# A change to a kernel

A Trainium2 kernel in raw Bass. Each change is traced through the code before it is run; then its result is given, and at the end why.

## The inputs

From the reference program:

~~~python
kernel_name = 'mk_flamingo_gated_d2_seqx_r8_2a051a'
~~~

The reference program's inputs, by name, type and shape:

~~~text
x: float32 [64, 128, 128]
ctx_1024: float32 [64, 77, 128]
mask_BxS2_bf1: bool [64, 77]
g_xattn: float32 [2]
g_ffn: float32 [2]
L0_xattn_Wq: float32 [128, 1024]
L0_xattn_Wk: float32 [128, 1024]
L0_xattn_Wv: float32 [128, 1024]
L0_xattn_Wo: float32 [1024, 128]
L0_xattn_bo: float32 [128]
L0_ffn_W_in: float32 [128, 512]
L0_ffn_b_in: float32 [512]
L0_ffn_W_out: float32 [512, 128]
L0_ffn_b_out: float32 [128]
L1_xattn_Wq: float32 [1024, 128]
L1_xattn_Wkv: float32 [2048, 128]
L1_xattn_Wout: float32 [128, 1024]
L1_xattn_b_out: float32 [128]
L1_ffn_W_fc: float32 [512, 128]
L1_ffn_W_proj: float32 [128, 512]
~~~

## The kernel

This version passes the check below. Parts that the changes do not touch are left out, as marked.

~~~python
from contextlib import ExitStack
import concourse.bass as bass
import concourse.mybir as mybir
F32 = mybir.dt.float32
F32R = mybir.dt.float32r
BF16 = mybir.dt.bfloat16
U8 = mybir.dt.uint8
ALU = mybir.AluOpType
ACT = mybir.ActivationFunctionType
X_AXIS = mybir.AxisListType.X
BATCH, QUERIES, KEYS, CH = 64, 128, 77, 128
HEADS, HEAD_DIM, FF = 16, 64, 512
INNER = HEADS * HEAD_DIM
GROUP = 4
GROUPS = BATCH // GROUP
PAIR = 2 * GROUP
HK = HEADS * KEYS
CHUNKS = -(-HK // 128)
LAST = HK - 128 * (CHUNKS - 1)
KEYCOLS = GROUP * KEYS
KEYPAD = KEYS + 1
UNITS = [(0, 6), (6, 12), (12, 16)]
BANKS3 = [(0, 4), (4, 8), (8, CHUNKS)]
FC = FF // 128
INNER_CHUNKS = INNER // 128
EPS = 1e-5
ROUND = 1.5 * 2.0 ** 23
MASKED = 2.0 ** 100
STEPS, BETA, THRESHOLD = 5, 0.9, 1.0
def wait(engine, sem, value):
    if not isinstance(value, int) or value > 0:
        engine.wait_ge(sem, value)
def settle(engine, p):
    engine.wait_ge(p["const"], 4)
def wait_alone(engine, p, sem, value):
    if not isinstance(value, int):
        value = engine.snap(value)
        engine.wait_ge(p["const"], 4)
    wait(engine, sem, value)
def carry(nc, p):
    nc.vector.memset(p["tick"][:, :], 0.0)
def columns(n0, n1):
    return 128 * n0, min(128 * n1, HK)
def fold_weights(nc, ctx, p, layer, w):
    names = ["q", "k", "v", "o"]
    turn = [n for n in names if n in w["turn"]]
    with ExitStack() as tmp:
        raw = {n: tmp.enter_context(nc.sbuf_tensor(f"w_raw_{n}{layer}", [128, INNER], F32)) for n in names}
        hd = {n: (tmp.enter_context(nc.sbuf_tensor(f"w_hd_{n}{layer}", [128, INNER_CHUNKS, 128], F32))[:, :, :]
                  if n in turn else raw[n][:, :].rearrange("p (j c) -> p j c", c=CH)) for n in names}
        gcol = tmp.enter_context(nc.sbuf_tensor(f"gcol{layer}", [128, 1], F32))
        borow = tmp.enter_context(nc.sbuf_tensor(f"borow{layer}", [128, CH], F32))
        banks = [tmp.enter_context(nc.psum_tensor(f"fold_bank{layer}_{i}", [128, 4, 128], F32)) for i in range(4)]
        sem = {n: tmp.enter_context(nc.semaphore(f"{n}_{layer}")) for n in
               ("w_q", "w_k", "w_v", "w_o", "gate_in", "bias_in", "turned", "turned_out", "folded", "hi_done",
                "lo_done", "gate_done")}
        block = tmp.enter_context(nc.Block())
        @block.sync
        def _(sp):
            for n in names:
                src = w[n] if n in turn else w[n].rearrange("(j p) c -> p j c", p=128)
                dst = raw[n][:, :] if n in turn else hd[n]
                sp.dma_start(dst, src).then_inc(sem["w_" + n], 16)
            if layer == 0:
                for c in range(4):
                    n = BATCH // 4
                    sp.dma_start(p["X"][:, n * c:n * c + n, :],
                                 w["x"][n * c:n * c + n].rearrange("b q d -> q b d")).then_inc(p["x_in"][c], 16)
        @block.gpsimd
        def _(pool):
            if layer == 0:
                nc.gpsimd.memset(p["ident"][:, :], 0.0).then_inc(p["const"], 1)
                nc.gpsimd.memset(p["identb"][:, :], 0.0).then_inc(p["const"], 1)
                nc.gpsimd.memset(p["half"][:, :], -0.5)
                nc.gpsimd.memset(p["ones"][:, :], 1.0)
                nc.gpsimd.memset(p["onesb"][:, :], 1.0)
                pool.wait_ge(p["const"], 2)
                for m in (p["ident"], p["identb"]):
                    nc.gpsimd.affine_select(out=m[:, :], in_=m[:, :], compare_op=ALU.not_equal, fill=1.0, base=0,
                                            pattern=[[-1, 128]], channel_multiplier=1).then_inc(p["const"], 1)
        @block.tensor
        def _(pe):
            pe.wait_ge(p["const"], 4)
            bank = 0
            for n in turn:
                pe.wait_ge(sem["w_" + n], 16)
                for half in range(2):
# ... lines 88 to 144 left out
def attention(nc, p, layer, ctx_dram, mask_dram):
    stats_after = layer == 0
    with ExitStack() as s:
        def sb(name, shape, dt=F32):
            return s.enter_context(nc.sbuf_tensor(f"{name}_{layer}", shape, dt))
        def ps(name, shape):
            return s.enter_context(nc.psum_tensor(f"{name}_{layer}", shape, F32))
        def sem(name):
            return s.enter_context(nc.semaphore(f"{name}_{layer}"))
        C = sb("C", [KEYPAD, 2, GROUP, CH])
        Chi = sb("Chi", [128, 2, KEYCOLS], F32R)
        Clo = sb("Clo", [128, 2, KEYCOLS], F32R)
        G = sb("G", [128, 2, GROUP, HEADS, KEYS])
        VT = sb("VT", [128, 2, GROUP, HK])
        V = sb("V", [128, CHUNKS, CH])
        E = [sb(f"E{i}", [128, HEADS, KEYS]) for i in range(2)]
        PT = sb("PT", [128, CHUNKS, QUERIES])
        XN = sb("XN", [128, GROUP, CH])
        XT = sb("XT", [128, 2, GROUP, QUERIES])
        BN = sb("BN", [128, GROUP, 6])
        MV = sb("MV", [128, GROUP, 2])
        MV2 = sb("MV2", [128, GROUP, 2])
        VE = sb("VE", [128, GROUP])
        RS = sb("RS", [128, GROUP])
        MX = sb("MX", [128, HEADS])
        SM = sb("SM", [128, HEADS])
        RC = sb("RC", [128, 2, HEADS])
        if layer == 1:
            M8 = sb("M8", [1, 2, KEYCOLS], U8)
            MB = sb("MB", [1, 2, KEYCOLS], BF16)
# ... lines 175 to 189 left out
        block = s.enter_context(nc.Block())
        def run(engine, slot):
            for k in range(PAIR):
                slot(k, k)
            with engine.Fori(1, BATCH // PAIR - 1) as i:
                for k in range(PAIR):
                    slot(i * PAIR + k, k)
            for k in range(PAIR):
                slot(BATCH - PAIR + k, k)
            slot(BATCH, 0)
        def later(t, n):
            return not isinstance(t, int) or t + n < BATCH
        def earlier(t, n):
            return not isinstance(t, int) or t - n >= 0
        @block.sync
        def _(sp):
            sp.wait_ge(padded, 2)
            def load(g, half, seen):
                src = ctx_dram[bass.ds(g * GROUP, GROUP)].rearrange("b k d -> k b d")
                settle(sp, p)
                wait(sp, ct_turned, seen)
                sp.dma_start(C[0:KEYS, half, :, :], src).then_inc(c_in[half], 16)
                if layer == 1:
                    settle(sp, p)
                    wait(sp, bias_ready, seen)
                    sp.dma_start(M8[0:1, half, :], mask_dram[0:1, bass.ds(g * KEYCOLS, KEYCOLS)]
                                 ).then_inc(m_in[half], 16)
# ... lines 217 to 222 left out
        def _(pe):
            def turn_context(g, half, landed):
                pe.wait_ge(c_in[half], landed)
                for b in range(GROUP):
                    last = nc.tensor.transpose(pO[:, b * KEYPAD:(b + 1) * KEYPAD], C[0:KEYPAD, half, b, :],
                                               p["ident"][0:KEYPAD, 0:KEYPAD])
                last.then_inc(ct_turned, 1)
            def turn_x(g):
                pe.wait_ge(xn_done, g + 1)
                for b in range(GROUP):
                    last = nc.tensor.transpose(pO[:, b * 128:b * 128 + 128], XN[:, b, :], p["ident"][:, :])
                last.then_inc(xt_turned, 1)
            def make(n, half, head, values):
                wait(pe, made_out, n)
                hi, lo = (p["Bhi"], p["Blo"]) if values else (p["Ahi"], p["Alo"])
                for i in range(2):
                    out = pP[:, i, 0:KEYCOLS]
                    nc.tensor.matmul(out, hi[:, head + i, :], Chi[:, half, :], start=True, stop=False)
                    nc.tensor.matmul(out, lo[:, head + i, :], Chi[:, half, :], start=False, stop=False)
                    last = nc.tensor.matmul(out, hi[:, head + i, :], Clo[:, half, :], start=False, stop=True)
                last.then_inc(made, 1)
# ... lines 244 to 253 left out
            def slot(t, k):
                half, b, g = k // GROUP, k % GROUP, (k // GROUP if isinstance(t, int) and t < PAIR else None)
                cur, prev = later(t, 0), earlier(t, 1)
                group = (t - b) // GROUP if isinstance(t, int) else (t - k) // GROUP + half
                nxt = cur and later(t, GROUP - b)
                made_before = 4 * GROUP + t * 4
                def pair(j):
                    if nxt:
                        if b == 0 and j == 0:
                            pe.wait_ge(chi_out, group + 2)
                            pe.wait_ge(clo_out, group + 2)
                        make(made_before + j, 1 - half, 4 * b + 2 * (j % 2), j >= 2)
                def scores(u):
                    if not cur:
                        return
                    if u == 0 and b == 0:
# ... lines 270 to 274 left out
                    if layer == 1:
                        if u == 0 and b == 0:
                            pe.wait_ge(bias_ready, group + 1)
                        bias = MB[0:1, half, b * KEYS:(b + 1) * KEYS].unsqueeze(1).to_broadcast(
                            [1, h1 - h0, KEYS])
                        nc.tensor.matmul(out, p["onesb"][0:1, :], bias, start=True, stop=False)
                    nc.tensor.matmul(out, XT[:, half, b, :], G[:, half, b, h0:h1, :].rearrange("p h k -> p (h k)"),
                                     start=layer == 0, stop=True).then_inc(score_ready, 1)
                prev_half, prev_b = ((k - 1) % PAIR) // GROUP, (k - 1) % GROUP
                def turn_values(n):
                    if not prev:
                        return
                    c0, c1 = BANKS3[n]
# ... lines 288 to 298 left out
                def turn_probs(n):
                    if not prev:
                        return
                    c0, c1 = BANKS3[n]
# ... lines 303 to 314 left out
                def weigh(n):
                    if not prev:
                        return
                    c0, c1 = BANKS3[n]
# ... lines 319 to 359 left out
        def _(act):
            def context_hi(g, half):
                act.wait_ge(ct_turned, g + 1)
                nc.scalar.activation(Chi[:, half, :].rearrange("p (b k) -> p b k", k=KEYS),
                                     pO[:, 0:GROUP * KEYPAD].rearrange("p (b k) -> p b k", k=KEYPAD)[:, :, 0:KEYS],
                                     ACT.Copy).then_inc(chi_out, 1)
            def x_out(g, half):
                act.wait_ge(xt_turned, g + 1)
                nc.scalar.activation(XT[:, half, :, :].rearrange("p b q -> p (b q)"), pO[:, :],
                                     ACT.Copy).then_inc(xt_out, 1)
            def make_out(n, half, head, values):
                act.wait_ge(made, n + 1)
                dst = VT[:, half, :, :].rearrange("p b (h k) -> p b h k", k=KEYS) if values else G[:, half]
                nc.scalar.activation(dst[:, :, head:head + 2, :].rearrange("p b h k -> p h b k"),
                                     pP[:, :, 0:KEYCOLS].rearrange("p h (b k) -> p h b k", k=KEYS),
                                     ACT.Copy).then_inc(made_out, 1)
# ... lines 376 to 380 left out
            def slot(t, k):
                half, b = k // GROUP, k % GROUP
                cur, prev = later(t, 0), earlier(t, 1)
                group = (t - b) // GROUP if isinstance(t, int) else (t - k) // GROUP + half
                nxt = cur and later(t, GROUP - b)
                def pair_out(j):
                    if nxt:
                        if b == 0 and j == 0:
                            wait(act, score_ready, t * 3)
                        if b == 0 and j == 2:
                            wait(act, v_turned, t * 3)
                        make_out(4 * GROUP + t * 4 + j, 1 - half, 4 * b + 2 * (j % 2), j >= 2)
                def exps(u):
                    if cur:
                        h0, h1 = UNITS[u]
                        act.wait_ge(shifted, t * 3 + u + 1)
                        e = E[k % 2][:, h0:h1, :]
                        nc.scalar.activation(e, e, ACT.Exp).then_inc(exp_done, 1)
                def probs_out(n):
                    if prev:
                        c0, c1 = BANKS3[n]
                        act.wait_ge(p_turned, (t - 1) * 3 + n + 1)
                        if n == 0:
                            wait(act, out_ready, t - 1)
                        nc.scalar.activation(PT[:, c0:c1, :], pT[(n + 1) % 2][:, 0:c1 - c0, :],
                                             ACT.Copy).then_inc(p_out, 1)
# ... lines 407 to 422 left out
        def _(dve):
            def context_lo(g, half):
                dve.wait_ge(chi_out, g + 1)
                nc.vector.tensor_tensor(Clo[:, half, :].rearrange("p (b k) -> p b k", k=KEYS),
                                        pO[:, 0:GROUP * KEYPAD].rearrange("p (b k) -> p b k", k=KEYPAD)[:, :, 0:KEYS],
                                        Chi[:, half, :].rearrange("p (b k) -> p b k", k=KEYS).bitcast(F32),
                                        ALU.subtract).then_inc(clo_out, 1)
            def mask_bias(g, half, landed):
                dve.wait_ge(m_in[half], landed)
                wait(dve, score_ready, (g - 1) * 3 * GROUP)
                nc.vector.tensor_scalar(MB[0:1, half, :], M8[0:1, half, :], MASKED, -MASKED,
                                        ALU.mult, ALU.add).then_inc(bias_ready, 1)
            def statistics(g):
                carry(nc, p)
# ... lines 437 to 445 left out
                wait(dve, rs_done, g)
                nc.vector.tensor_scalar(VE[:, :], MV[:, :, 1], EPS, None, ALU.add).then_inc(ve_done, 1)
            def normalise(g):
                dve.wait_ge(rs_done, g + 1)
                wait(dve, xt_turned, g)
                for b in range(GROUP):
                    last = nc.vector.tensor_scalar(XN[:, b, :], p["X"][:, g * GROUP + b, :], MV[:, b, 0:1],
                                                   RS[:, b:b + 1], ALU.subtract, ALU.mult)
                last.then_inc(xn_done, 1)
            def statistics_after(g):
# ... lines 456 to 459 left out
                rows = p["X"][:, bass.ds(g * GROUP, GROUP), :]
                nc.vector.tensor_reduce(p["rowmax"][:, bass.ds(g * GROUP, GROUP)], rows, X_AXIS, ALU.max)
                nc.vector.tensor_reduce(p["rowmin"][:, bass.ds(g * GROUP, GROUP)], rows, X_AXIS, ALU.min)
                dve.wait_ge(bn2_done, g + 1)
# ... lines 464 to 481 left out
            def slot(t, k):
# ... lines 483 to 486 left out
                def row_max(u):
                    if cur:
                        h0, h1 = UNITS[u]
                        dve.wait_ge(score_ready, t * 3 + u + 1)
                        nc.vector.tensor_reduce(MX[:, h0:h1],
                                                pS[u][:, 0:(h1 - h0) * KEYS].rearrange("p (h k) -> p h k", k=KEYS),
                                                X_AXIS, ALU.max).then_inc(max_done, 1)
                def shift(u):
                    if cur:
                        h0, h1 = UNITS[u]
                        if u == 0:
                            wait(dve, p_turned, (t - 1) * 3)
                        dve.wait_ge(max_done, t * 3 + u + 1)
                        nc.vector.tensor_tensor(E[k % 2][:, h0:h1, :],
                                                pS[u][:, 0:(h1 - h0) * KEYS].rearrange("p (h k) -> p h k", k=KEYS),
                                                MX[:, h0:h1].unsqueeze(2).to_broadcast([128, h1 - h0, KEYS]),
                                                ALU.subtract).then_inc(shifted, 1)
                def values_out(n):
                    if prev:
                        c0, c1 = BANKS3[n]
                        dve.wait_ge(v_turned, (t - 1) * 3 + n + 1)
                        if n == 0:
                            wait(dve, out_ready, t - 1)
                        nc.vector.tensor_copy(V[:, c0:c1, :], pT[n % 2][:, 0:c1 - c0, :]).then_inc(v_out, 1)
                def residual(back):
                    dve.wait_ge(out_ready, t - back + 1)
                    dve.wait_ge(xb_done, (t - back - (b - back) % GROUP) // GROUP + 1 if isinstance(t, int)
                                else (group if b >= back else group - 1) + 1)
                    row = p["X"][:, t - back, :]
                    nc.vector.scalar_tensor_tensor(out=row, in0=pO[:, 0:CH], scalar=p["gate"][:, 0:1], in1=row,
                                                   op0=ALU.mult, op1=ALU.add).then_inc(x_done, 1)
                row_max(0)
                if earlier(t, 2):
# ... lines 520 to 539 left out
                if cur:
                    dve.wait_ge(exp_done, (t + 1) * 3)
                    nc.vector.tensor_reduce(SM[:, :], E[k % 2][:, :, :], X_AXIS, ALU.add).then_inc(sum_done, 1)
                    dve.wait_ge(sum_done, t + 1)
                    nc.vector.reciprocal(RC[:, k % 2, :], SM[:, :]).then_inc(recip_done, 1)
                else:
                    dve.wait_ge(out_ready, BATCH)
                    row = p["X"][:, BATCH - 1, :]
                    nc.vector.scalar_tensor_tensor(out=row, in0=pO[:, 0:CH], scalar=p["gate"][:, 0:1], in1=row,
                                                   op0=ALU.mult, op1=ALU.add).then_inc(x_done, 1)
                    if stats_after:
                        dve.wait_ge(x_done, BATCH)
                        statistics_after(GROUPS - 1)
            def slot_with_loads(t, k):
                if layer == 0 and isinstance(t, int) and t == PAIR - 1:
                    for c in range(1, 4):
                        dve.wait_ge(p["x_in"][c], 16)
                slot(t, k)
            run(dve, slot_with_loads)
        @block.gpsimd
        def _(pool):
            def inverse_deviation(g):
                pool.wait_ge(ve_done, g + 1)
                wait(pool, xn_done, g)
                nc.gpsimd.tensor_tensor(RS[:, :], VE[:, :], p["half"][:, 0:GROUP], ALU.pow).then_inc(rs_done, 1)
            def add_bias(g):
                pool.wait_ge(xn_done, g + 1)
                rows = p["X"][:, bass.ds(g * GROUP, GROUP), :]
                nc.gpsimd.tensor_tensor(rows, rows, p["gbias"][:, :].unsqueeze(1).to_broadcast([128, GROUP, CH]),
                                        ALU.add).then_inc(xb_done, 1)
            inverse_deviation(0)
            add_bias(0)
            def slot(t, k):
# ... lines 573 to 580 left out
                if cur:
                    pool.wait_ge(recip_done, t + 1)
                    for n in range(2):
                        h0, h1 = n * HEADS // 2, (n + 1) * HEADS // 2
# ... lines 585 to 588 left out
def quantised_ffn(nc, p, w):
    with ExitStack() as s:
        def sb(name, shape, dt=F32):
            return s.enter_context(nc.sbuf_tensor(name, shape, dt))
        def sem(name):
            return s.enter_context(nc.semaphore(name))
        HID = sb("HID", [128, GROUPS, FC, 512])
        WIN = sb("WIN", [128, FF], BF16)
        WOUT = sb("WOUT", [128, FC, CH])
# ... lines 598 to 606 left out
        with ExitStack() as q:
            wi = q.enter_context(nc.sbuf_tensor("wi", [128, FF], F32))
            wr = q.enter_context(nc.sbuf_tensor("wr", [128, FC, 128], F32))
            wq = q.enter_context(nc.sbuf_tensor("wq", [128, FC, 128], BF16))
            am = q.enter_context(nc.sbuf_tensor("am", [128, 2, FC], F32))
            sc = q.enter_context(nc.sbuf_tensor("sc", [128, 2, FC], F32))
            inv = q.enter_context(nc.sbuf_tensor("inv", [128, 2, FC], F32))
            gcol = q.enter_context(nc.sbuf_tensor("gcol_f0", [128, 1], F32))
            brow = q.enter_context(nc.sbuf_tensor("brow_f0", [128, CH], F32))
            var = q.enter_context(nc.sbuf_tensor("var", [128, BATCH], F32))
            up = q.enter_context(nc.sbuf_tensor("up", [128, BATCH], F32))
            down = q.enter_context(nc.sbuf_tensor("down", [128, BATCH], F32))
            col = q.enter_context(nc.sbuf_tensor("col", [128, 4], F32))
            pW = q.enter_context(nc.psum_tensor("pW", [128, FC, 128], F32))
            pB = q.enter_context(nc.psum_tensor("pB", [128, FF], BF16))
            pA = q.enter_context(nc.psum_tensor("pA", [128, 512], F32))
            pC = q.enter_context(nc.psum_tensor("pC", [128, 512], F32))
            d = {n: q.enter_context(nc.semaphore(f"f0_{n}")) for n in ("wi", "wo", "g", "b", "bi")}
            turned, back, step, root, tanh, turned_max, spread = (
                q.enter_context(nc.semaphore(f"f0_{n}")) for n in
# ... lines 627 to 629 left out
            def _(sp):
                sp.dma_start(wi[:, :], w["W_in"]).then_inc(d["wi"], 16)
                sp.dma_start(WOUT[:, :, :], w["W_out"].rearrange("(c p) n -> p c n", p=128)).then_inc(d["wo"], 16)
                sp.dma_start(gcol[:, :], w["gate"].partition_broadcast(128)).then_inc(d["g"], 16)
                sp.dma_start(brow[:, :], w["b_out"].partition_broadcast(128)).then_inc(d["b"], 16)
                with nc.allow_non_contiguous_dma("512 bias values, once"):
                    sp.dma_start(b_in[:, :], w["b_in"].rearrange("(c p) -> p c", p=128)).then_inc(d["bi"], 16)
            @block.scalar
            def _(act):
                act.wait_ge(d["g"], 16)
                nc.scalar.activation(gate[:, :], gcol[:, :], ACT.Tanh).then_inc(tanh, 1)
                act.wait_ge(step, 1)
                nc.scalar.activation(var[:, :], var[:, :], ACT.Sqrt).then_inc(root, 1)
# ... lines 643 to 651 left out
                nc.tensor.matmul(pC[:, 0:1], p["ones"][0:1, :], col[0:1, 2:3], start=True, stop=True
                                 ).then_inc(spread, 1)
# ... lines 654 to 658 left out
            def _(dve):
                count = [0]
                def done(ins):
                    count[0] += 1
                    ins.then_inc(step, 1)
                    dve.wait_ge(step, count[0])
# ... lines 665 to 687 left out
                for c in range(FC):
                    nc.vector.tensor_scalar(wr[:, c, :], pW[:, c, :], sc[:, 0, c:c + 1], ROUND, ALU.mult, ALU.add)
                    nc.vector.tensor_scalar(WOUT[:, c, :], WOUT[:, c, :], sc[:, 1, c:c + 1], ROUND, ALU.mult, ALU.add)
                nc.vector.reciprocal(inv[:, :, :], sc[:, :, :])
                nc.vector.drain()
# ... lines 693 to 703 left out
        with ExitStack() as q:
            XN = [q.enter_context(nc.sbuf_tensor(f"u_xn{i}", [128, GROUP, CH], F32)) for i in range(2)]
            XQ = [q.enter_context(nc.sbuf_tensor(f"u_xq{i}", [128, GROUP, CH], F32)) for i in range(2)]
            HI = [q.enter_context(nc.sbuf_tensor(f"u_hi{i}", [128, 512], BF16)) for i in range(2)]
            LO = [q.enter_context(nc.sbuf_tensor(f"u_lo{i}", [128, 512], BF16)) for i in range(2)]
            pX = [q.enter_context(nc.psum_tensor(f"u_px{i}", [128, 512], F32)) for i in range(2)]
            pU = [q.enter_context(nc.psum_tensor(f"u_pu{i}", [128, 512], F32)) for i in range(FC)]
            xn_ready, added, xq_ready, xq_turned, hi_out, lo_out, up_ready, gelu_done, biased = (
                q.enter_context(nc.semaphore("u_" + n)) for n in
                ("xn_ready", "added", "xq_ready", "xq_turned", "hi_out", "lo_out", "up_ready", "gelu_done", "biased"))
            block = q.enter_context(nc.Block())
            def pairs(engine, step):
                with engine.Fori(0, GROUPS // 2 - 1) as i:
                    for half in range(2):
                        step(i * 2 + half, half)
                for half in range(2):
                    step(GROUPS - 2 + half, half)
            def more(g):
                return not isinstance(g, int) or g + 1 < GROUPS
            @block.tensor
            def _(pe):
                def turn(g, half):
                    pe.wait_ge(xq_ready, g + 1)
                    for b in range(GROUP):
                        last = nc.tensor.transpose(pX[half][:, 128 * b:128 * b + 128], XQ[half][:, b, :],
                                                   p["ident"][:, :])
                    last.then_inc(xq_turned, 1)
                turn(0, 0)
                def step(g, half):
                    if more(g):
                        turn(g + 1, 1 - half)
                    pe.wait_ge(hi_out, g + 1)
                    pe.wait_ge(lo_out, g + 1)
                    for c in range(FC):
                        wait(pe, gelu_done, g * FC + (c - FC + 1))
                        nc.tensor.matmul(pU[c][:, :], WIN[:, 128 * c:128 * c + 128], HI[half][:, :],
                                         start=True, stop=False)
                        nc.tensor.matmul(pU[c][:, :], WIN[:, 128 * c:128 * c + 128], LO[half][:, :],
                                         start=False, stop=True).then_inc(up_ready, 1)
# ... lines 743 to 750 left out
            def _(act):
                def high(g, half):
                    act.wait_ge(xq_turned, g + 1)
                    if not isinstance(g, int) or g >= 2:
                        act.wait_ge(up_ready, (g - 1) * FC)
                    nc.scalar.activation(HI[half][:, :], pX[half][:, :], ACT.Copy).then_inc(hi_out, 1)
                high(0, 0)
                def step(g, half):
                    if more(g):
                        high(g + 1, 1 - half)
                    for c in range(FC):
                        act.wait_ge(up_ready, g * FC + c + 1)
                        nc.scalar.activation(HID[:, g, c, :], pU[c][:, :], ACT.Gelu, bias=b_in[:, c:c + 1],
                                             scale=in_scale[:, c:c + 1]).then_inc(gelu_done, 1)
# ... lines 765 to 772 left out
            def _(dve):
                def quantise(g, half):
                    if not isinstance(g, int) or g >= 2:
                        dve.wait_ge(xq_turned, g - 1)
                    for b in range(GROUP):
# ... lines 778 to 782 left out
                    nc.vector.tensor_scalar(XN[half][:, :, :], XN[half][:, :, :], sx[:, 0:1], ROUND,
                                            ALU.mult, ALU.add).then_inc(added, 1)
                    dve.wait_ge(added, g + 1)
                    nc.vector.tensor_scalar(XQ[half][:, :, :], XN[half][:, :, :], ROUND, None,
                                            ALU.subtract).then_inc(xq_ready, 1)
                def low(g, half):
                    dve.wait_ge(hi_out, g + 1)
                    if not isinstance(g, int) or g >= 2:
                        dve.wait_ge(up_ready, (g - 1) * FC)
                    nc.vector.tensor_tensor(LO[half][:, :], pX[half][:, :], HI[half][:, :],
                                            ALU.subtract).then_inc(lo_out, 1)
                def largest(g):
                    dve.wait_ge(gelu_done, (g + 1) * FC)
                    nc.vector.tensor_reduce(amax[:, bass.ds(g, 1)], HID[:, g, :, :].rearrange("p c n -> p (c n)"),
                                            X_AXIS, ALU.max, apply_absolute_value=True)
                quantise(0, 0)
                low(0, 0)
                quantise(1, 1)
                def step(g, half):
                    if more(g):
                        low(g + 1, 1 - half)
                    if not isinstance(g, int) or g + 2 < GROUPS:
                        quantise(g + 2, half)
                    largest(g)
# ... lines 807 to 811 left out
                for half in range(2):
                    step(GROUPS - 2 + half, half)
            @block.gpsimd
            def _(pool):
                with pool.Fori(0, GROUPS) as g:
                    pool.wait_ge(xn_ready, g + 1)
                    rows = p["X"][:, bass.ds(g * GROUP, GROUP), :]
                    nc.gpsimd.tensor_tensor(rows, rows, gbias[:, :].unsqueeze(1).to_broadcast([128, GROUP, CH]),
                                            ALU.add)
        with ExitStack() as q:
            HQ = [q.enter_context(nc.sbuf_tensor(f"d_hq{i}", [128, FC, 512], F32)) for i in range(2)]
            col = q.enter_context(nc.sbuf_tensor("d_col", [128, 4], F32))
            pA = q.enter_context(nc.psum_tensor("d_pA", [128, 512], F32))
            pC = q.enter_context(nc.psum_tensor("d_pC", [128, 512], F32))
            pD = [q.enter_context(nc.psum_tensor(f"d_pd{i}", [128, 512], F32)) for i in range(2)]
            step_, turned_max, spread, added, hq_ready, down_ready, x_done = (
                q.enter_context(nc.semaphore("d_" + n)) for n in
# ... lines 829 to 831 left out
            def _(pe):
                pe.wait_ge(step_, 1)
                nc.tensor.transpose(pA[0:1, 0:128], col[:, 0:1], p["ident"][:, :]).then_inc(turned_max, 1)
                pe.wait_ge(step_, 3)
                nc.tensor.matmul(pC[:, 0:1], p["ones"][0:1, :], col[0:1, 2:3], start=True, stop=True
                                 ).then_inc(spread, 1)
                def step(g, half):
                    pe.wait_ge(hq_ready, g + 1)
                    if not isinstance(g, int) or g >= 2:
                        pe.wait_ge(x_done, g - 1)
                    for b in range(GROUP):
                        for c in range(FC):
                            last = nc.tensor.matmul(pD[half][:, 128 * b:128 * b + 128],
                                                    HQ[half][:, c, 128 * b:128 * b + 128], WOUT[:, c, :],
                                                    start=c == 0, stop=c == FC - 1)
                    last.then_inc(down_ready, 1)
# ... lines 848 to 853 left out
            def _(dve):
                count = [0]
                def done(ins):
                    count[0] += 1
                    ins.then_inc(step_, 1)
                    dve.wait_ge(step_, count[0])
                done(nc.vector.tensor_reduce(col[:, 0:1], amax[:, :], X_AXIS, ALU.max))
                dve.wait_ge(turned_max, 1)
                done(nc.vector.tensor_reduce(col[0:1, 1:2], pA[0:1, 0:128], X_AXIS, ALU.max))
                done(nc.vector.tensor_scalar(col[0:1, 2:3], col[0:1, 1:2], 1e-8, None, ALU.max))
                dve.wait_ge(spread, 1)
                done(nc.vector.reciprocal(col[:, 3:4], pC[:, 0:1]))
# ... lines 866 to 868 left out
                def quantise(g, half):
                    if not isinstance(g, int) or g >= 2:
                        dve.wait_ge(down_ready, g - 1)
                    nc.vector.tensor_scalar(HQ[half][:, :, :], HID[:, g, :, :], sh[:, 0:1], ROUND,
                                            ALU.mult, ALU.add).then_inc(added, 1)
                    dve.wait_ge(added, g + 1)
                    nc.vector.tensor_scalar(HQ[half][:, :, :], HQ[half][:, :, :], ROUND, None,
                                            ALU.subtract).then_inc(hq_ready, 1)
                def residual(g, half):
                    dve.wait_ge(down_ready, g + 1)
                    rows = p["X"][:, bass.ds(g * GROUP, GROUP), :].rearrange("p b d -> p (b d)")
                    nc.vector.scalar_tensor_tensor(out=rows, in0=pD[half][:, :], scalar=small[:, 0:1], in1=rows,
                                                   op0=ALU.mult, op1=ALU.add).then_inc(x_done, 1)
                quantise(0, 0)
                quantise(1, 1)
# ... lines 884 to 889 left out
def spiking_ffn(nc, p, w, out_dram):
    with ExitStack() as s:
        def sb(name, shape, dt=F32):
            return s.enter_context(nc.sbuf_tensor("s_" + name, shape, dt))
        def ps(name, shape):
            return s.enter_context(nc.psum_tensor("s_" + name, shape, F32))
        def sem(name):
            return s.enter_context(nc.semaphore("s_" + name))
# ... lines 898 to 900 left out
        WP = sb("WP", [128, FC, CH])
        gcol, gate = sb("gcol", [128, 1]), sb("gate", [128, 1])
        BN, MV, VE, RS = sb("BN", [128, GROUP, 6]), sb("MV", [128, 2, GROUP, 2]), sb("VE", [128, GROUP]), sb("RS", [128, GROUP])
        XC = sb("XC", [128, GROUP, CH])
        XN = sb("XN", [128, GROUP, CH])
        Xhi = [sb(f"Xhi{i}", [128, 512], F32R) for i in range(2)]
        Xlo = [sb(f"Xlo{i}", [128, 512], F32R) for i in range(2)]
        R = [sb(f"R{i}", [128, FC, 512]) for i in range(2)]
        R2 = [sb(f"R2{i}", [128, FC, 512]) for i in range(2)]
        Y = [sb(f"Y{i}", [128, 512]) for i in range(2)]
        MEM = [sb(f"MEM{i}", [128, 512]) for i in range(2)]
        SPK = [sb(f"SPK{i}", [128, 512], BF16) for i in range(2)]
        O = [sb(f"O{i}", [128, GROUP, CH]) for i in range(2)]
# ... lines 914 to 922 left out
        up_ready, relu_done, square_done, y_ready, y_out, o_ready = (sem(n) for n in (
            "up_ready", "relu_done", "square_done", "y_ready", "y_out", "o_ready"))
        leaked, mem_done, spiked, counted = (sem(n) for n in ("leaked", "mem_done", "spiked", "counted"))
        stored = [sem("stored0"), sem("stored1")]
        block = s.enter_context(nc.Block())
        LATER = STEPS - 1
        def run(engine, step):
            for half in range(2):
                step(half, half)
            with engine.Fori(1, GROUPS // 2 - 1) as i:
                for half in range(2):
                    step(i * 2 + half, half)
            for half in range(2):
                step(GROUPS - 2 + half, half)
        def has(g, n):
            return not isinstance(g, int) or 0 <= g + n < GROUPS
        @block.sync
        def _(sp):
            sp.dma_start(raw_fc[:, :, :], w["W_fc"].rearrange("(c p) d -> p c d", p=128)).then_inc(in_fc, 16)
            sp.dma_start(raw_proj[:, :], w["W_proj"]).then_inc(in_proj, 16)
            sp.dma_start(gcol[:, :], w["gate"].partition_broadcast(128)).then_inc(in_gate, 16)
            def step(g, half):
                settle(sp, p)
                sp.wait_ge(o_ready, g + 1)
                sp.dma_start(out_dram[bass.ds(g * GROUP, GROUP)].rearrange("b q d -> q b d"),
                             O[half][:, :, :]).then_inc(stored[half], 16)
            run(sp, step)
            for half in range(2):
                sp.wait_ge(stored[half], 16 * (GROUPS // 2))
        @block.tensor
        def _(pe):
# ... lines 954 to 962 left out
            def turn(g):
                pe.wait_ge(xn_done, g + 1)
                wait(pe, xlo_out, g)
                for b in range(GROUP):
                    last = nc.tensor.transpose(pX[:, 128 * b:128 * b + 128], XN[:, b, :], p["ident"][:, :])
                last.then_inc(xt_turned, 1)
            def up(g, half):
                pe.wait_ge(xhi_out, g + 1)
                pe.wait_ge(xlo_out, g + 1)
                for c in range(FC):
                    wait(pe, relu_done, g * FC + (c - 1))
                    f = slice(128 * c, 128 * c + 128)
                    out = pU[c % 2][:, :]
                    nc.tensor.matmul(out, Fhi[:, f], Xhi[half][:, :], start=True, stop=False)
                    nc.tensor.matmul(out, Flo[:, f], Xhi[half][:, :], start=False, stop=False)
                    nc.tensor.matmul(out, Fhi[:, f], Xlo[half][:, :], start=False, stop=True).then_inc(up_ready, 1)
            def down(g, half):
                pe.wait_ge(square_done, (g + 1) * FC)
                if has(g, -2):
                    pe.wait_ge(leaked, (g - 1) * LATER)
                    pe.wait_ge(y_out, g - 1)
                for b in range(GROUP):
                    for c in range(FC):
                        last = nc.tensor.matmul(pY[half][:, 128 * b:128 * b + 128],
                                                R2[half][:, c, 128 * b:128 * b + 128], WP[:, c, :],
                                                start=c == 0, stop=c == FC - 1)
                last.then_inc(y_ready, 1)
            def count(g):
                for k in range(STEPS):
                    if k == 0:
                        wait(pe, o_ready, g)
                    pe.wait_ge(spiked, g * STEPS + k + 1)
                    nc.tensor.matmul(pC[:, :], p["identb"][:, :], SPK[k % 2][:, :], start=k == 0,
                                     stop=k == LATER).then_inc(counted, 1)
            pe.wait_ge(w_hi, 2)
            pe.wait_ge(w_lo, 1)
            turn(0)
            up(0, 0)
            def step(g, half):
                if has(g, 1):
                    turn(g + 1)
                down(g, half)
                if has(g, 1):
                    up(g + 1, 1 - half)
                count(g)
            run(pe, step)
        @block.scalar
        def _(act):
# ... lines 1011 to 1016 left out
            def x_hi(g, half):
                act.wait_ge(xt_turned, g + 1)
                if has(g, -2):
                    act.wait_ge(up_ready, (g - 1) * FC)
                nc.scalar.activation(Xhi[half][:, :], pX[:, :], ACT.Copy).then_inc(xhi_out, 1)
            def hidden(g, half):
                for c in range(FC):
                    act.wait_ge(up_ready, g * FC + c + 1)
                    if c == 0 and has(g, -2):
                        act.wait_ge(square_done, (g - 1) * FC)
                    nc.scalar.activation(R[half][:, c, :], pU[c % 2][:, :], ACT.Relu).then_inc(relu_done, 1)
                for c in range(FC):
                    act.wait_ge(relu_done, g * FC + c + 1)
                    if c == 0 and has(g, -2):
                        act.wait_ge(y_ready, g - 1)
                    nc.scalar.activation(R2[half][:, c, :], R[half][:, c, :], ACT.Square).then_inc(square_done, 1)
            x_hi(0, 0)
            hidden(0, 0)
            def step(g, half):
                if has(g, 1):
                    x_hi(g + 1, 1 - half)
                act.wait_ge(y_ready, g + 1)
                if has(g, -2):
                    act.wait_ge(spiked, (g - 2) * STEPS + 1)
                    act.wait_ge(mem_done, (g - 2) * LATER + 1)
                nc.scalar.activation(Y[half][:, :], pY[half][:, :], ACT.Copy).then_inc(y_out, 1)
                if has(g, 1):
                    hidden(g + 1, 1 - half)
            run(act, step)
        @block.vector
        def _(dve):
            dve.wait_ge(w_hi, 1)
            nc.vector.tensor_tensor(Flo[:, :], pU[0][:, :], Fhi[:, :].bitcast(F32), ALU.subtract).then_inc(w_lo, 1)
            dve.wait_ge(tanh, 1)
            nc.vector.tensor_scalar(gate[:, :], gate[:, :], 1.0 / STEPS, None, ALU.mult)
            def norm(g, half):
                carry(nc, p)
# ... lines 1054 to 1064 left out
                wait(dve, rs_done, g)
                nc.vector.tensor_scalar(VE[:, :], MV[:, half, :, 1], EPS, None, ALU.add).then_inc(ve_done, 1)
            def x_lo(g, half):
                dve.wait_ge(xhi_out, g + 1)
                if has(g, -2):
                    dve.wait_ge(up_ready, (g - 1) * FC)
                nc.vector.tensor_tensor(Xlo[half][:, :], pX[:, :], Xhi[half][:, :].bitcast(F32),
                                        ALU.subtract).then_inc(xlo_out, 1)
            def spikes(g, half):
                dve.wait_ge(y_out, g + 1)
                mem = Y[half]
                for k in range(LATER):
                    step = g * LATER + k
                    wait(dve, mem_done, step)
                    nc.vector.scalar_tensor_tensor(out=pM[:, :], in0=mem[:, :], scalar=BETA, in1=pY[half][:, :],
                                                   op0=ALU.mult, op1=ALU.add).then_inc(leaked, 1)
                    dve.wait_ge(leaked, step + 1)
                    if k >= 2:
                        dve.wait_ge(spiked, g * STEPS + k)
                    else:
                        wait(dve, spiked, g * STEPS + (k - 1))
                    nc.vector.scalar_tensor_tensor(out=MEM[k % 2][:, :], in0=mem[:, :], scalar=THRESHOLD,
                                                   in1=pM[:, :], op0=ALU.is_gt, op1=ALU.subtract,
                                                   reverse1=True).then_inc(mem_done, 1)
                    mem = MEM[k % 2]
            def store(g, half):
                dve.wait_ge(counted, (g + 1) * STEPS)
                if has(g, -2):
                    dve.wait_ge(stored[half], (g - half) * 8)
                nc.vector.scalar_tensor_tensor(
                    out=O[half][:, :, :].rearrange("p b d -> p (b d)"), in0=pC[:, :], scalar=gate[:, 0:1],
                    in1=p["X"][:, bass.ds(g * GROUP, GROUP), :].rearrange("p b d -> p (b d)"),
                    op0=ALU.mult, op1=ALU.add).then_inc(o_ready, 1)
            norm(0, 0)
            norm(1, 1)
            x_lo(0, 0)
            def step(g, half):
                if has(g, 1):
                    x_lo(g + 1, 1 - half)
                if has(g, 2):
                    norm(g + 2, half)
                if has(g, -1):
                    store(g + (-1), 1 - half)
                spikes(g, half)
            run(dve, step)
            store(GROUPS - 1, 1)
        @block.gpsimd
        def _(pool):
            def normalise(g, half):
                pool.wait_ge(ve_done, g + 1)
                wait(pool, xn_done, g)
                nc.gpsimd.tensor_tensor(RS[:, :], VE[:, :], p["half"][:, 0:GROUP], ALU.pow).then_inc(rs_done, 1)
                pool.wait_ge(mv_done, g + 1)
                nc.gpsimd.tensor_tensor(XC[:, :, :], p["X"][:, bass.ds(g * GROUP, GROUP), :],
                                        MV[:, half, :, 0:1].to_broadcast([128, GROUP, CH]),
                                        ALU.subtract).then_inc(xc_done, 1)
                pool.wait_ge(rs_done, g + 1)
                pool.wait_ge(xc_done, g + 1)
                wait(pool, xt_turned, g)
                nc.gpsimd.tensor_tensor(XN[:, :, :], XC[:, :, :], RS[:, :].unsqueeze(2).to_broadcast([128, GROUP, CH]),
                                        ALU.mult).then_inc(xn_done, 1)
            def spike(g, half):
                for k in range(STEPS):
                    if k == 0:
                        mem, ready, number = Y[half], y_out, g + 1
                    else:
                        mem, ready, number = MEM[(k - 1) % 2], mem_done, g * LATER + k
                    wait_alone(pool, p, counted, g * STEPS + (k - 1))
                    wait_alone(pool, p, ready, number)
                    nc.gpsimd.tensor_scalar(SPK[k % 2][:, :], mem[:, :], THRESHOLD, None, ALU.is_gt).then_inc(spiked, 1)
            normalise(0, 0)
            normalise(1, 1)
            def step(g, half):
                spike(g, half)
                if has(g, 2):
                    normalise(g + 2, half)
            run(pool, step)
def program(nc, a, out):
    with ExitStack() as s:
        def sb(name, shape, dt=F32):
            return s.enter_context(nc.sbuf_tensor(name, shape, dt))
        p = {
            "X": sb("X", [128, BATCH, CH]), "ident": sb("ident", [128, 128]), "identb": sb("identb", [128, 128], BF16),
            "ones": sb("ones", [1, 128]), "tick": sb("tick", [128, 1]), "onesb": sb("onesb", [1, 128], BF16), "half": sb("half", [128, GROUP]),
            "gate": sb("gate", [128, 1]), "gbias": sb("gbias", [128, CH]), "mv": sb("mv", [128, BATCH, 2]),
            "rowmax": sb("rowmax", [128, BATCH]), "rowmin": sb("rowmin", [128, BATCH]),
            "x_in": [s.enter_context(nc.semaphore(f"x_in{c}")) for c in range(4)],
            "const": s.enter_context(nc.semaphore("const")),
        }
        def folded(layer, w, mask):
            with ExitStack() as f:
                for n in ("Ahi", "Alo", "Bhi", "Blo"):
                    p[n] = f.enter_context(nc.sbuf_tensor(f"{n}{layer}", [128, HEADS, 128], F32R))
                fold_weights(nc, f, p, layer, w)
                attention(nc, p, layer, a["ctx_1024"], mask)
        folded(0, {"q": a["L0_xattn_Wq"], "k": a["L0_xattn_Wk"], "v": a["L0_xattn_Wv"], "o": a["L0_xattn_Wo"],
                   "turn": "qkv", "bias": a["L0_xattn_bo"], "gate": a["g_xattn"][0:1], "x": a["x"]}, None)
        quantised_ffn(nc, p, {"W_in": a["L0_ffn_W_in"], "b_in": a["L0_ffn_b_in"], "W_out": a["L0_ffn_W_out"],
                              "b_out": a["L0_ffn_b_out"], "gate": a["g_ffn"][0:1]})
        folded(1, {"q": a["L1_xattn_Wq"], "k": a["L1_xattn_Wkv"][0:INNER], "v": a["L1_xattn_Wkv"][INNER:2 * INNER],
                   "o": a["L1_xattn_Wout"], "turn": "o", "bias": a["L1_xattn_b_out"], "gate": a["g_xattn"][1:2]},
               a["mask_BxS2_bf1"])
        spiking_ffn(nc, p, {"W_fc": a["L1_ffn_W_fc"], "W_proj": a["L1_ffn_W_proj"], "gate": a["g_ffn"][1:2]}, out)
def kernel(**inputs):
    import numpy as _np
    import concourse.bacc as _bacc
    from concourse import mybir as _mybir
    from concourse.bass_utils import run_bass_kernel_spmd as _run
    nc = _bacc.Bacc("TRN2", target_bir_lowering=False, num_devices=1)
    arrays, aps = {}, {}
    for name, value in inputs.items():
        v = _np.ascontiguousarray(value)
        if v.dtype == _np.bool_:
            v = v.view(_np.uint8).reshape(1, -1)
        arrays[f"in_{name}"] = v
        aps[name] = nc.dram_tensor(f"in_{name}", v.shape, _mybir.dt.from_np(v.dtype), kind="ExternalInput").ap()
    out = nc.dram_tensor("out_0", (BATCH, QUERIES, CH), _mybir.dt.float32, kind="ExternalOutput").ap()
    program(nc, aps, out)
    r = _run(nc, [arrays], core_ids=[0])
    return r.results[0]["out_0"]
~~~

## The check

Each version is built for the chip and then run in the instruction-level simulator with its race detector on. The run must end, and the outputs must be finite and agree with the reference within bounds. A version can fail by a data race, a semaphore race, a deadlock, NaN or inf, wrong values, a read of memory that it has not written, or a refusal by the build. The simulator fills memory that was never written with NaN and refuses most reads of bytes that still belong to an earlier tile. The race detector takes semaphore waits and drains, with what follows from them, as order. Queue order serves between TensorE's matmuls and transposes, except in the row-tile case below; on another engine it does not order a compute instruction's write after an earlier compute instruction's read, whatever the distance. It also counts as data races, when nothing orders them, two engines on one PSUM bank and 32-partition quadrant, reads included; two matmuls from different row tiles of one tiling mode into one bank and quadrant; and two Pool instructions in which different Q7 cores both read or both write the same 16 partitions, the cores being counted from each operand's start partition. A wait on an engine's compute instruction covers its earlier compute instructions. Most reads of SBUF or PSUM bytes last written under another tensor's name are refused, padding included.

## Change 1, to the kernel above

~~~diff
--- before.py
+++ after.py
@@ -32,13 +32,10 @@
         engine.wait_ge(sem, value)
 def settle(engine, p):
     engine.wait_ge(p["const"], 4)
-def wait_alone(engine, p, sem, value):
-    if not isinstance(value, int):
-        value = engine.snap(value)
-        engine.wait_ge(p["const"], 4)
-    wait(engine, sem, value)
 def carry(nc, p):
     nc.vector.memset(p["tick"][:, :], 0.0)
+def carry_pool(nc, p):
+    nc.gpsimd.tensor_tensor(p["tock"][:, :], p["half"][:, 0:1], p["half"][:, 0:1], ALU.max)
 def columns(n0, n1):
     return 128 * n0, min(128 * n1, HK)
 def fold_weights(nc, ctx, p, layer, w):
@@ -1129,8 +1126,9 @@
                         mem, ready, number = Y[half], y_out, g + 1
                     else:
                         mem, ready, number = MEM[(k - 1) % 2], mem_done, g * LATER + k
-                    wait_alone(pool, p, counted, g * STEPS + (k - 1))
-                    wait_alone(pool, p, ready, number)
+                    pool.wait_ge(ready, number)
+                    wait(pool, counted, g * STEPS + (k - 1))
+                    carry_pool(nc, p)
                     nc.gpsimd.tensor_scalar(SPK[k % 2][:, :], mem[:, :], THRESHOLD, None, ALU.is_gt).then_inc(spiked, 1)
             normalise(0, 0)
             normalise(1, 1)
@@ -1145,7 +1143,7 @@
             return s.enter_context(nc.sbuf_tensor(name, shape, dt))
         p = {
             "X": sb("X", [128, BATCH, CH]), "ident": sb("ident", [128, 128]), "identb": sb("identb", [128, 128], BF16),
-            "ones": sb("ones", [1, 128]), "tick": sb("tick", [128, 1]), "onesb": sb("onesb", [1, 128], BF16), "half": sb("half", [128, GROUP]),
+            "ones": sb("ones", [1, 128]), "tick": sb("tick", [128, 1]), "tock": sb("tock", [128, 1]), "onesb": sb("onesb", [1, 128], BF16), "half": sb("half", [128, GROUP]),
             "gate": sb("gate", [128, 1]), "gbias": sb("gbias", [128, CH]), "mv": sb("mv", [128, BATCH, 2]),
             "rowmax": sb("rowmax", [128, BATCH]), "rowmin": sb("rowmin", [128, BATCH]),
             "x_in": [s.enter_context(nc.semaphore(f"x_in{c}")) for c in range(4)],
~~~

### Trace

1. The diff, hunk by hunk.
   - Hunk 1 deletes `wait_alone` and adds `carry_pool`, a Pool `tensor_tensor` with `ALU.max`. It reads `p["half"][:, 0:1]` twice and writes `p["tock"]`, [128, 1] F32.
   - Hunk 2, in `spike`, replaces the two `wait_alone` calls by `pool.wait_ge(ready, number)`, then `wait(pool, counted, ...)`, then `carry_pool(nc, p)`. The `tensor_scalar` into `SPK[k % 2]` stays.
   - Hunk 3 allocates `tock` in `p`.

2. Names and space. The printed uses of `wait_alone` are the two in `spike`, and both are replaced. The allocation adds 4 bytes per partition before any padding. The large printed stage holds `HID` at 131072 bytes, `X` at 32768 and `HQ` at 16384, 180224 together, plus small tensors, against about 212992 usable. The growth does not matter.

3. Legality of `carry_pool`. All three operands are [128, 1] F32 in SBUF from partition 0, and no PSUM is involved. Pool already runs `tensor_tensor` in the same form with `pow`, `subtract`, `mult` and `add`, and `max` is another elementwise ALU operation, named in the Trainium skill's GPSIMD page as something Pool can do, though slowly. Both inputs are the same bytes.

4. Who writes `half`, and is it written first? Layer 0 has `nc.gpsimd.memset(p["half"][:, :], -0.5)`. Two `affine_select` instructions later on the same engine raise `const` to 4. `pe.wait_ge(p["const"], 4)` therefore covers that memset, and attention's Pool work hangs on PE and DVE results that follow. The deleted wait on `const` in `wait_alone` was not the only order before this read. `tock` is written and read nowhere, so nothing can read it unwritten or as NaN.

5. Are the waits on data preserved? For k = 0 the values are `y_out` >= g + 1 and `counted` >= 5g - 1; for k >= 1, `mem_done` >= 4g + k and `counted` >= 5g + k - 1.
   - First trip, g = 0: k = 0 waits `y_out` 1 and skips -1; k = 1 waits `mem_done` 1 and skips 0; k = 2 waits 2 and `counted` 1; k = 4 waits 4 and 3.
   - Middle trip, g = 7: k = 0 waits `y_out` 8 and `counted` 34; k = 1 waits `mem_done` 29 and `counted` 35.
   - Last trip, g = 15: k = 4 waits `mem_done` 64 and `counted` 78. DVE makes 16 * 4 = 64 `mem_done`, so 64 is reached.

   `number` is never below 1, so dropping the helper's zero test on `ready` is harmless.

6. Does the carry between the waits and the `tensor_scalar` let the latter start early? Both waits come before the carry on the Pool stream, and the Trainium skill's PSUM page calls Pool's queue strict FIFO. The `tensor_scalar` cannot pass an instruction held by a semaphore. What it reads was written by ACT or DVE, and that producer is covered by the wait; it takes nothing from the carry. The GPSIMD page warns that cores drift apart between consecutive instructions, but the waits have already been met before any core reaches the carry.

7. Are the `SPK` slots free at each write? At k >= 2 the slot was read by matmul k - 2 of this group, and `counted` 5g + k - 1 includes it. At k = 1 the slot's last reader is k = 3 of the previous group, number 5g - 1, and `counted` 5g covers it. At k = 0 the last reader is k = 4, number 5g, while the wait is only 5g - 1. Is there a gap? `y_out` g + 1 follows `y_ready` g + 1, which comes from `down(g)`, issued on PE after `count(g - 1)`. A wait on PE's later instruction covers the earlier ones, so matmul 5g is done.

8. Register waits: can `counted` and `ready` stand next to each other without `snap` and the filler wait? `normalise` on the same engine issues `rs_done`, `xc_done` and `xt_turned` in a row with register expressions inside the loop. Here the pattern is two in a row before an engine instruction. No register is rewritten by hand, so no stale value arises.

9. Deadlock: the same two thresholds are demanded in the other order, and both are monotone. Pool issues nothing between them that either producer needs, so swapping them makes no cycle. No increment is added, so no semaphore gains a second way of being met.

10. The new writes: is `tock` raced by itself? Take the carries at k - 1 and k in one group.
   - `mem_done` 4g + k comes from DVE iteration k - 1, which for k = 3 or 4 waited for `spiked` 5g + k - 1. That covers spikes 0 to k - 2, not k - 1.
   - `counted` 5g + k - 1 covers the same spikes.

   So carry k - 1 precedes carry k by queue order alone, with one `tensor_scalar` between. Across groups, `y_out` g + 1 implies `count(g - 1)` waited for `spiked` 5g, so those pairs are ordered by semaphores.

11. Is this write-after-write pair a fault? The check denies queue order outside TensorE for a write after an earlier read; `tock` has no reader, and `half` has no later writer. The Pool clause concerns different Q7 cores writing the same 16 partitions; both carries start at partition 0, so core j writes partitions 16j to 16j + 15 in each. The GPSIMD page says core k starts instruction N + 1 only after its own share of N, which keeps the two writes in sequence on each core. Whether the detector also demands a semaphore for same-core write after write is not spelled out, and this remains the residual doubt. The value is the same -0.5 each time, so the numbers cannot change.

12. Does the carry collide with other Pool instructions? `normalise` reads `half` columns 0 to 3 from partition 0, and the carry reads column 0 from partition 0, so cores match. The `tensor_scalar` touches `Y`, `MEM` and `SPK`, disjoint from `tock`.

13. Weighing: steps 5 to 9 close on quoted waits, and space and operands close at once. The riskiest new access is the repeated write of `tock`, closed by each Q7 core working through its own partitions in order, with no reader anywhere. The forecast is a pass, with a data race on `tock` as the alternative.

Verdict before the run: it passes the check (chance of passing: 72 in 100).

### Result

The version was refused by the build.

~~~text
AssertionError: tensor_tensor on nc.gpsimd: max with in0 dt.float32, in1 dt.float32 and out dt.float32 has no Pool-engine datapath: with a floating-point out the Pool engine runs only pow, or add, subtract and mult on floating-point inputs (neuron-cc: NCC_IBIR766 "the Pool engine only supports pow/add/subtract/mult for float TensorTensor", or NCC_IXCG966 / NCC_IXCG083 when in0 is a 32- or 64-bit integer); use nc.vector.tensor_tensor
  line 928, in run: step(half, half)
  line 1136, in step: spike(g, half)
  line 1131, in spike: carry_pool(nc, p)
  line 38, in carry_pool: nc.gpsimd.tensor_tensor(p["tock"][:, :], p["half"][:, 0:1], p["half"][:, 0:1], ALU.max)
~~~

## Trying a fix

The message refuses the `tensor_tensor` in `carry_pool`: with a floating-point output, Pool runs only `pow`, or `add`, `subtract` and `mult` on floating-point inputs. `half` and `tock` take `sb`'s default F32, so `ALU.max` has no Pool datapath. Lines 928, 1136 and 1131 show the call path: `run`'s first `step(half, half)`, then `spike`, then the carry. Hunk 1 set it off; step 3 wrongly took `max` for legal. The printed Pool `tensor_tensor` calls use `pow`, `subtract`, `mult` and `add`, so none repeats the slip. The repair has to supply an allowed operation on Pool itself: moving the carry to `nc.vector`, as the message suggests, would put no instruction behind Pool's waits. `ALU.mult` keeps the operands and writes 0.25 to `tock`, which nothing reads.

~~~diff
--- before.py
+++ after.py
@@ -36,5 +36,5 @@
     nc.vector.memset(p["tick"][:, :], 0.0)
 def carry_pool(nc, p):
-    nc.gpsimd.tensor_tensor(p["tock"][:, :], p["half"][:, 0:1], p["half"][:, 0:1], ALU.max)
+    nc.gpsimd.tensor_tensor(p["tock"][:, :], p["half"][:, 0:1], p["half"][:, 0:1], ALU.mult)
 def columns(n0, n1):
     return 128 * n0, min(128 * n1, HK)
~~~

`ALU.mult` is on the message's list, and `normalise` already uses it on Pool in F32, so the refusal goes. The waits and counts stay as they were. What the refusal may have hidden is the repeated write of `tock`: it starts at partition 0 every time, so each Q7 core writes its own partitions, and DVE's `carry` rewrites `tick` in the same way. The adjacent register waits in the loop remain the smaller doubt. A pass is likely. Chance of passing: 84 in 100.

The patched version failed with a data race.

~~~text
RaceCondition: Single-core race (core 0)
WRITE(tock) without proper synchronization with prior op WRITE(tock) which is Pool instruction #356, but this WRITE is only synchronized with Pool instructions through #355.
Prior Instruction I-10976 :  PL TensorTensor wait:S[s_y_out]>=1 out=[dt.float32@tock_set:[[1, 128], [1, 1]]] in=[dt.float32@half_set:[[4, 128], [1, 1]], dt.float32@half_set:[[4, 128], [1, 1]]] op=AluOpType.mult 
Current Instruction I-10979 :  PL TensorTensor wait:S[s_mem_done]>=1 out=[dt.float32@tock_set:[[1, 128], [1, 1]]] in=[dt.float32@half_set:[[4, 128], [1, 1]], dt.float32@half_set:[[4, 128], [1, 1]]] op=AluOpType.mult 
~~~

### A second try, on top of the first

The first cause was right and the refusal is gone; it hid a race on `tock`, the doubt of step 11. Pool #356 is the carry at k = 0 of the first trip, under `y_out` >= 1. The current write is the carry at k = 1, under `mem_done` >= 1. That increment comes from DVE's k = 0, which skips its `spiked` wait, and the `counted` wait at k = 1 is for 0, so nothing covers #356. Later neighbours lack it too: at k >= 2, `counted` 5g + k - 1 follows `spiked` 5g + k - 1, hence only carries up to k - 2. Two alternating columns suffice: reuse at distance two has that cover, and across groups `y_out` g + 1 follows `count(g - 1)`. Waiting on `spiked` would serve, but adds waits.

~~~diff
--- before.py
+++ after.py
@@ -35,6 +35,6 @@
 def carry(nc, p):
     nc.vector.memset(p["tick"][:, :], 0.0)
-def carry_pool(nc, p):
-    nc.gpsimd.tensor_tensor(p["tock"][:, :], p["half"][:, 0:1], p["half"][:, 0:1], ALU.mult)
+def carry_pool(nc, p, i):
+    nc.gpsimd.tensor_tensor(p["tock"][:, i:i + 1], p["half"][:, 0:1], p["half"][:, 0:1], ALU.mult)
 def columns(n0, n1):
     return 128 * n0, min(128 * n1, HK)
@@ -1129,5 +1129,5 @@
                     pool.wait_ge(ready, number)
                     wait(pool, counted, g * STEPS + (k - 1))
-                    carry_pool(nc, p)
+                    carry_pool(nc, p, k % 2)
                     nc.gpsimd.tensor_scalar(SPK[k % 2][:, :], mem[:, :], THRESHOLD, None, ALU.is_gt).then_inc(spiked, 1)
             normalise(0, 0)
@@ -1144,5 +1144,5 @@
         p = {
             "X": sb("X", [128, BATCH, CH]), "ident": sb("ident", [128, 128]), "identb": sb("identb", [128, 128], BF16),
-            "ones": sb("ones", [1, 128]), "tick": sb("tick", [128, 1]), "tock": sb("tock", [128, 1]), "onesb": sb("onesb", [1, 128], BF16), "half": sb("half", [128, GROUP]),
+            "ones": sb("ones", [1, 128]), "tick": sb("tick", [128, 1]), "tock": sb("tock", [128, 2]), "onesb": sb("onesb", [1, 128], BF16), "half": sb("half", [128, GROUP]),
             "gate": sb("gate", [128, 1]), "gbias": sb("gbias", [128, CH]), "mv": sb("mv", [128, BATCH, 2]),
             "rowmax": sb("rowmax", [128, BATCH]), "rowmin": sb("rowmin", [128, BATCH]),
~~~

Neighbouring carries now write different bytes. Each column is reused on the same schedule as `SPK[k % 2]`, behind the same waits, and those writes passed before the change. Column 0 at k = 4 and k = 0 of the next group is ordered through `count` and `down`. The cost is 4 bytes per partition and no new wait. What remains is a fault later in the loop, such as the adjacent register waits; a pass is likely. Chance of passing: 86 in 100.

The patched version passed the check.

The run confirms the patch for the check: no refusal and no race on `tock`; it was not run on a chip. `ALU.mult` cures the refusal, and alternating columns separate neighbouring writes without a new wait. Nothing reads `tock` and every carry of the first try writes the same 0.25, so the race reported there could not change an output; the columns remove the overlap that the detector reports. `carry_pool` stays, and nothing of the change is given up but 4 bytes per partition. The first try's comparison, "in the same way", did not hold: in the loop of `spiking_ffn`, DVE's waits on its own `leaked` stand between one `norm` call's write of `tick` and the next, and no such wait stood between the carries at neighbouring `k`.

## Why change 1 failed

The rule that decides the first fault is the build's: a Pool `tensor_tensor` with a floating-point output takes only a short list of operations, and `max` is not on it. Before the change `spike` held no `tensor_tensor`, so nothing there met the rule.

The second rule came out in the first try's run: on Pool, queue order does not order two writes of the same bytes for the race detector. A semaphore wait or a drain has to cover the earlier one, or the bytes have to differ. No `tock` existed before the change, and `SPK[k % 2]` alternates between two buffers.

On a chip. The build refuses this version, so no program exists and nothing reaches a chip.

The trace in hindsight. Step 3 went wrong. It claimed that `max` is "another elementwise ALU operation, named in the Trainium skill's GPSIMD page as something Pool can do, though slowly". That page's engine-selection table sends elementwise add/mul/max to VectorE and advises against GPSIMD. Slowness was read as support.

The kernel before the change gave a warning: there, every printed Pool `tensor_tensor` uses `pow`, `subtract`, `mult` or `add`, and every printed `ALU.max` is issued on `nc.vector`. That is consistent with the restriction but does not state it.

Step 10 was right that neighbouring carries had only queue order between them. Step 11 named the doubt, and step 13 then took it as closed by each Q7 core working in order. The first try's run shows that the detector does not accept that order.

To carry over. When a change adds a Pool `tensor_tensor` with a floating-point output, check its operation against pow, add, subtract and mult, the last three on floating-point inputs, before tracing order; a remark that an operation is slow on Pool does not show that Pool accepts it. Then check repeated writes of a scratch tile: on Pool, the race detector wants a wait or a drain that covers the earlier write, or other bytes for the new one, even when nothing reads the tile.
